# A change to a kernel

A Trainium2 kernel in raw Bass. Each change is traced through the code before it is run; then its result is given, and at the end why.

## The inputs

From the reference program:

~~~python
kernel_name = 'mk_adaln_ffn_d1_seqx_r4_26e5df'
_drawn_inputs = setup_inputs
def setup_inputs(seed: int=0):
    np.random.seed(seed)
    _w = jnp.asarray
    def _rec_inputs():
        import jax
        import jax.numpy as jnp
        _rk = jax.random.key(seed)
        x = -7.109e-05 + 0.9999 * jax.random.normal(jax.random.fold_in(_rk, 1), (128, 64, 1024), jnp.float32)
        _lenS = 64 - jax.random.randint(jax.random.fold_in(_rk, 7), (128,), 0, max(1, 64 // 4) + 1, jnp.int32)
        _lenS2 = 64 - jax.random.randint(jax.random.fold_in(_rk, 8), (128,), 0, max(1, 64 // 4) + 1, jnp.int32)
        itok_B_0_15 = jax.random.randint(jax.random.fold_in(_rk, 11), (128,), 0, 16, jnp.int32)
        return (x, itok_B_0_15)
    x, itok_B_0_15 = _rec_inputs()
    def _L0_cond_setup():
        import jax, jax.numpy as jnp
        import numpy as np
        B, C, T = (64, 64, 1024)
        S, D = (16, 64)
        key = jax.random.key(seed)
        k1, k2, k3 = jax.random.split(key, 3)
        x = jax.random.normal(k1, (B, C, T), dtype=jnp.float32)
        condition = jax.random.randint(k2, (B,), 0, S, dtype=jnp.int64)
        bound = float(np.sqrt(6.0 / C))
        weights = jax.random.uniform(k3, (S, C, D), dtype=jnp.float32, minval=-bound, maxval=bound)
        return {'x': x, 'condition': condition, 'weights': weights}
    _L0_cond_all = _L0_cond_setup()
    _L0_cond_in = {k: v for k, v in _L0_cond_all.items() if k in ('weights',)}
    del _L0_cond_all
    def _L0_ffn_setup():
        import jax, jax.numpy as jnp
        import numpy as np
        BATCH, TOK, DIM, OUT = (4, 512, 1024, 1024)
        E, R, TOP_K = (8, 16, 2)
        SCALING = 16.0 / R
        key = jax.random.key(seed)
        ks = jax.random.split(key, 6)
        return {'x': jax.random.normal(ks[0], (BATCH, TOK, DIM), dtype=jnp.float32), 'W_base': jax.random.normal(ks[1], (OUT, DIM), dtype=jnp.float32) / np.sqrt(DIM), 'b_base': jax.random.normal(ks[2], (OUT,), dtype=jnp.float32) * 0.01, 'W_gate': jax.random.normal(ks[3], (E, DIM), dtype=jnp.float32) * 0.01, 'A': jax.random.normal(ks[4], (E, R, DIM), dtype=jnp.float32) / np.sqrt(DIM), 'B': jax.random.normal(ks[5], (OUT, OUT // OUT * R * 0 + R), dtype=jnp.float32)[None].repeat(E, 0) * 0.0 + jax.random.normal(ks[5], (E, OUT, R), dtype=jnp.float32) * 0.02}
    _L0_ffn_all = _L0_ffn_setup()
    _L0_ffn_in = {k: v for k, v in _L0_ffn_all.items() if k in ('W_base', 'b_base', 'W_gate', 'A', 'B')}
    del _L0_ffn_all
    return {'x': x, 'itok_B_0_15': itok_B_0_15, 'L0_cond_weights': _L0_cond_in['weights'], 'L0_ffn_W_base': _L0_ffn_in['W_base'], 'L0_ffn_b_base': _L0_ffn_in['b_base'], 'L0_ffn_W_gate': _L0_ffn_in['W_gate'], 'L0_ffn_A': _L0_ffn_in['A'], 'L0_ffn_B': _L0_ffn_in['B']}
def setup_inputs(seed=0):
    import zlib
    import numpy as np
    out = dict(_drawn_inputs(seed))
    spreads = {}
    factors = {'L0_ffn_b_base': 8.0}
    for name, (base, spread) in spreads.items():
        noise = np.random.default_rng([zlib.crc32(name.encode()), seed]).standard_normal(out[name].shape)
        drawn = base * np.exp(spread * noise) if base else spread * noise
        out[name] = jnp.asarray(drawn.astype(out[name].dtype))
    for name, factor in factors.items():
        out[name] = (out[name] * factor).astype(out[name].dtype)
    return out
~~~

## The kernel

This version passes the check below.

~~~python
from contextlib import ExitStack
import concourse.bass as bass
from concourse import mybir
F32 = mybir.dt.float32
F32R = mybir.dt.float32r
I32 = mybir.dt.int32
U32 = mybir.dt.uint32
BF16 = mybir.dt.bfloat16
ALU = mybir.AluOpType
ACT = mybir.ActivationFunctionType
P = 128
BANK = 512
BASE_COLS = [226, 218, 290, 290]
X, Y = 0, 1
B11, B21, B22, NT4, T1, T2, T3 = range(7)
A11, A12, A21, A22 = range(4)
WARM_UP = 12
def adaln_ffn(nc, x, x_t, cond, cond_w, w_t, b_t, b_base, out):
    ROWS, T = x.shape
    C, S, D = cond_w.shape
    ER, O = b_t.shape
    COLS = w_t.shape[1]
    HG = COLS - O
    E = HG - ER
    RANK = ER // E
    TILES = ROWS // P
    KT = T // P
    KH = KT // 2
    PAIRS = TILES // 2
    NB = COLS // 4
    base_at = [sum(BASE_COLS[:c]) for c in range(4)]
    H0_AT = BASE_COLS[0]
    EH = ER // 2
    base_in = [0, EH + E, 0, 0]
    assert C == D == P // 2 and ER == P and E == 8 and sum(BASE_COLS) == O and H0_AT + EH == EH + E + BASE_COLS[1] == NB
    with ExitStack() as ctx:
        def sb(name, shape, dt=F32):
            return ctx.enter_context(nc.sbuf_tensor(name, shape, dt))
        def shared(name, other, shape):
            with nc.sbuf_tensor(name, shape, F32) as whole:
                pass
            return whole, sb(other, shape, F32R)
        def psum(name):
            return ctx.enter_context(nc.psum_tensor(name, [P, BANK], F32))
        def sem(name):
            return ctx.enter_context(nc.semaphore(name))
        cond_sb = sb("cond_sb", [1, cond.shape[1]], I32)
        table = sb("table", [P, S, 2, D], F32R)
        w_hi = sb("w_hi", [P, 2, 7, KH, NB], F32R)
        w_sum, w_lo = shared("w_sum", "w_lo", [P, 2, 7, KH, NB])
        b_hi = sb("b_hi", [P, O], F32R)
        b_raw, b_lo = shared("b_raw", "b_lo", [P, O])
        bias = sb("bias", [P, COLS])
        ident = sb("ident", [P, P])
        expert = sb("expert", [P, E])
        with nc.sbuf_tensor("table_raw", [P, S, D], F32) as table_raw:
            pass
        o_a = sb("o_sb0", [P, O])
        with nc.sbuf_tensor("a_hi2", [P, KH, P], F32R) as a21_hi, nc.sbuf_tensor("a_lo2", [P, KH, P], F32R) as a21_lo:
            pass
        o_sb = [o_a, sb("o_sb1", [P, O])]
        with nc.sbuf_tensor("zeros", [P, BANK], BF16) as zeros:
            pass
        hw, hwt_hi = shared("hw", "hwt_hi", [P, P])
        hwt_lo = sb("hwt_lo", [P, P], F32R)
        raw = [sb(f"raw{j}", [P, KH, P]) for j in range(4)]
        a_hi = [a21_hi if j == A21 else sb(f"a_hi{j}", [P, KH, P], F32R) for j in range(4)]
        a_lo = [a21_lo if j == A21 else sb(f"a_lo{j}", [P, KH, P], F32R) for j in range(4)]
        s_hi = [sb(f"s_hi{j}", [P, KH, P], F32R) for j in range(3)]
        s_sum, s_lo = zip(*[shared(f"s_sum{j}", f"s_lo{j}", [P, KH, P]) for j in range(3)])
        mix = [sb(f"mix{t}", [P, 2, P], F32R) for t in range(2)]
        z_hi_a = sb("z_hi0", [P, 2, NB], F32R)
        z_hi_b = sb("z_hi1", [P, 4, NB], F32R)
        z_sum, z_lo = zip(*[shared(f"z_sum{t}", f"z_lo{t}", [P, 4, NB]) for t in range(2)])
        top = sb("top", [P, 8])
        top_at = sb("top_at", [P, 8], U32)
        one = sb("one", [P, 2])
        e = sb("e", [P, 1])
        den = sb("den", [P, 1])
        e_inv = sb("e_inv", [P, 1])
        eq0 = sb("eq0", [P, E])
        ps_a = [psum(f"ps_a{s}") for s in range(2)]
        ps_b = [psum(f"ps_b{s}") for s in range(2)]
        ps_bank = [psum(f"ps_out{c}") for c in range(4)]
        ps_hwt = ps_bank[3][:, 0:P]
        ps_expert, ps_eq1, ps_route = (ps_bank[3][:, P + j * E:P + (j + 1) * E] for j in range(3))
        OUT3 = P + 4 * E
        ps_out = [ps_bank[c][:, 0:NB] for c in range(3)] + [ps_bank[3][:, OUT3:OUT3 + NB]]
        S2_AT, S3_AT, S1_AT = 0, 1, 2
        s2_hi, s2_lo, s2 = s_hi[S2_AT], s_lo[S2_AT], s_sum[S2_AT]
        s3_hi, s3_lo, s3 = s_hi[S3_AT], s_lo[S3_AT], s_sum[S3_AT]
        s1_hi, s1_lo, s1 = s_hi[S1_AT], s_lo[S1_AT], s_sum[S1_AT]
        last_hw, last_hwt_hi, last_hwt_lo = s3[:, 0, :], s3_hi[:, 0, :], s3_hi[:, 1, :]
        GROUPS = ("B11", "B21", "B12", "B22")
        SIDES = ("left", "right")
        s_cond_in = sem("cond_in")
        s_table_in = sem("table_in")
        s_b_in = sem("b_in")
        s_bias_in = sem("bias_in")
        s_w_in = {(g, s): [sem(f"{g}{s}_in{h}") for h in range(2)] for g in GROUPS for s in (X, Y)}
        s_one = sem("one_made")
        s_zeros = sem("zeros_made")
        s_warm = sem("exp_warm")
        s_mix_clear = sem("mix_clear")
        s_ident = sem("ident_made")
        s_iota = sem("iota_made")
        s_table_hi = sem("table_hi_made")
        s_table_lo = sem("table_lo_made")
        s_b_hi = sem("b_hi_made")
        s_b_lo = sem("b_lo_made")
        s_w0_hi = {g: sem(f"{g}_hi_made") for g in GROUPS}
        s_w0_lo = {g: sem(f"{g}_lo_made") for g in GROUPS}
        s_t_sum = {t: sem(f"T{t}_summed") for t in (1, 2, 3, 4)}
        s_t_hi = {t: sem(f"T{t}_hi_made") for t in (1, 2, 3, 4)}
        s_t_lo = {t: sem(f"T{t}_lo_made") for t in (1, 2, 3, 4)}
        s_first = [[sem(f"first_z{t}_{side}") for side in SIDES] for t in range(2)]
        s_b12_used = [sem(f"B12{s}_used") for s in range(2)]
        s_a11_used = sem("pair0_A11_used")
        s_raw_in = [sem(f"raw{j}_in") for j in range(4)]
        s_a_hi = [sem(f"a{j}_hi_ready") for j in range(4)]
        s_a_lo = [sem(f"a{j}_lo_ready") for j in range(4)]
        s_s_sum = {j: sem(f"S{j}_summed") for j in (1, 2, 3, 4)}
        s_s_hi = {j: sem(f"S{j}_hi_ready") for j in (1, 2, 3, 4)}
        s_s_lo = {j: sem(f"S{j}_lo_ready") for j in (1, 2, 3, 4)}
        s_p = {j: sem(f"P{j}_summed") for j in (1, 2, 3, 4, 5, 6, 7)}
        s_p1_out = sem("P1_copied")
        s_u2 = sem("P1_P6_added")
        s_u3 = sem("P1_P6_P7_added")
        s_z_sum = [[sem(f"z{t}_{side}_added") for side in SIDES] for t in range(2)]
        s_z_hi = [[sem(f"z{t}_{side}_hi_ready") for side in SIDES] for t in range(2)]
        s_z_lo = [[sem(f"z{t}_{side}_lo_ready") for side in SIDES] for t in range(2)]
        s_x_in = [sem(f"x_in{t}") for t in range(2)]
        s_seed = [sem(f"out_{side}_seeded") for side in SIDES]
        s_seed_last = sem("last_b_seeded")
        s_x_bias = [sem(f"x{t}_block3_bias_added") for t in range(2)]
        s_bias_clear = sem("bias_clear")
        s_opened = sem("out_banks_opened")
        s_mix_half = [sem(f"mix{t}_half_ready") for t in range(2)]
        s_mix = [sem(f"mix{t}_ready") for t in range(2)]
        s_mixed = [[sem(f"mixed{t}_{side}") for side in SIDES] for t in range(2)]
        s_h = sem("h_copied")
        s_top = sem("top_ready")
        s_top_at = sem("top_at_ready")
        s_expert = sem("expert_in_psum")
        s_eq = sem("eq_ready")
        s_e = sem("exp_ready")
        s_den = sem("den_ready")
        s_e_inv = sem("e_inv_ready")
        s_route = sem("route_ready")
        s_hw = sem("hw_ready")
        s_hwt = sem("hwt_ready")
        s_hwt_hi = sem("hwt_hi_ready")
        s_hwt_lo = sem("hwt_lo_ready")
        s_out_mm = [[sem(f"out{t}_{side}_summed") for side in SIDES] for t in range(2)]
        s_out = [[sem(f"out{t}_{side}_ready") for side in SIDES] for t in range(2)]
        s_stored = [sem(f"stored{t}") for t in range(2)]
        def base(c):
            return slice(base_at[c], base_at[c] + BASE_COLS[c])
        def blocks(p, c):
            return 2 * p + c % 2 + 1
        def upto(p, s):
            return 2 * p - 1 + s
        def base_of(tile, c):
            return tile[:, base_in[c]:base_in[c] + BASE_COLS[c]]
        def block_of(c):
            return slice(c * NB, (c + 1) * NB)
        def ks(h):
            return slice(2 * h, 2 * h + 2)
        def as_f32(tile):
            return tile.bitcast(F32)
        def z_hi(t, c):
            return z_hi_b[:, c] if t else z_hi_a[:, c % 2]
        def pairs(engine, first, step):
            first()
            with engine.Fori(2, PAIRS - 1) as p:
                step(p, False)
            step(PAIRS - 1, True)
        home = {"B11": T1, "B21": NT4, "B12": T3, "B22": T2}
        block = ctx.enter_context(nc.Block())
        @block.sync
        def _(sp):
            w_src = w_t.rearrange("(k p) n -> p k n", p=P)
            def load_w(g, s):
                half, c = {"B11": (0, s), "B21": (1, s), "B12": (0, 2 + s), "B22": (1, 2 + s)}[g]
                for h in range(2):
                    sp.dma_start(w_sum[:, s, home[g], ks(h), :],
                                 w_src[:, half * KH + 2 * h:half * KH + 2 * h + 2, block_of(c)])\
                        .then_inc(s_w_in[g, s][h], 16)
            def load_raw(p, j):
                tile, half = 2 * p + j // 2, j % 2
                src = x_t[tile] if isinstance(tile, int) else \
                    x_t[bass.ds(tile, 1)].rearrange("a p k r -> (a p) k r")
                sp.dma_start(raw[j][:], src[:, half * KH:(half + 1) * KH, :]).then_inc(s_raw_in[j], 16)
            def load_x(p, t):
                sp.dma_start(o_sb[t][:], x[bass.ds((2 * p + t) * P, P), :]).then_inc(s_x_in[t], 16)
            def store(p, t):
                sp.wait_ge(s_out[t][1], blocks(p, 3))
                sp.dma_start(out[bass.ds((2 * p + t) * P, P), :], o_sb[t][:]).then_inc(s_stored[t], 16)
            load_raw(0, A11)
            load_w("B11", X)
            load_raw(0, A21)
            load_w("B11", Y)
            load_raw(0, A12)
            load_w("B21", X)
            load_raw(0, A22)
            load_w("B21", Y)
            load_w("B12", X)
            for b in range(2):
                sp.dma_start(table_raw[b * C:(b + 1) * C], cond_w).then_inc(s_table_in, 16)
            load_w("B12", Y)
            for c in range(4):
                sp.dma_start(base_of(bias[:, block_of(c)], c),
                             b_base[:, base(c)].to_broadcast([P, BASE_COLS[c]])).then_inc(s_bias_in, 16)
            load_w("B22", X)
            sp.wait_ge(s_a_lo[A11], 1)
            load_raw(1, A11)
            sp.wait_ge(s_a_lo[A21], 1)
            load_raw(1, A21)
            load_w("B22", Y)
            sp.wait_ge(s_a_lo[A22], 1)
            load_raw(1, A22)
            sp.dma_start(b_raw[:], b_t).then_inc(s_b_in, 16)
            sp.wait_ge(s_a_lo[A12], 1)
            load_raw(1, A12)
            sp.wait_ge(s_table_lo, 1)
            load_x(0, 0)
            sp.wait_ge(s_b12_used[Y], 1)
            load_x(0, 1)
            def step(p, last, first=False):
                if first:
                    sp.wait_ge(s_a_lo[A11], 2)
                elif not last:
                    sp.wait_ge(s_s_sum[2], p)
                if not last:
                    load_raw(p + 1, A11)
                    load_raw(p + 1, A21)
                store(p - 1, 0)
                if not last:
                    sp.wait_ge(s_a_lo[A22], p + 1)
                    load_raw(p + 1, A22)
                sp.wait_ge(s_stored[0], 16 * p)
                load_x(p, 0)
                if not last:
                    sp.wait_ge(s_s_lo[4], p)
                    load_raw(p + 1, A12)
                store(p - 1, 1)
                sp.wait_ge(s_stored[1], 16 * p)
                load_x(p, 1)
            pairs(sp, lambda: step(1, False, True), step)
            for t, c in ((0, 0), (0, 1), (0, 2), (1, 0), (1, 1), (1, 2), (1, 3), (0, 3)):
                sp.wait_ge(s_out[t][c // 2], blocks(PAIRS - 1, c))
                sp.dma_start(out[(TILES - 2 + t) * P:(TILES - 1 + t) * P, base(c)], o_sb[t][:, base(c)])\
                    .then_inc(s_stored[t], 16)
            sp.wait_ge(s_stored[0], 16 * (PAIRS + 3))
            sp.wait_ge(s_stored[1], 16 * (PAIRS + 3))
        @block.gpsimd
        def _(pool):
            for t in range(2):
                pool.memset(as_f32(mix[t][:]), 0.0).then_inc(s_mix_clear, 1)
            pool.memset(ident[:], 0.0).then_inc(s_mix_clear, 1)
            pool.iota(expert[:], [[1, E]], base=0, channel_multiplier=0,
                      allow_small_or_imprecise_dtypes=True).then_inc(s_iota, 1)
            pool.wait_ge(s_mix_clear, 3)
            pool.affine_select(out=ident[:], in_=ident[:], compare_op=ALU.not_equal, fill=1.0, base=0,
                               pattern=[[-1, P]], channel_multiplier=1).then_inc(s_ident, 1)
            def a_rest(p, j):
                pool.wait_ge(s_a_hi[j], p + 1)
                pool.tensor_tensor(a_lo[j][:], raw[j][:], as_f32(a_hi[j][:]), ALU.subtract).then_inc(s_a_lo[j], 1)
            def s_rest(p, j, whole, hi, lo):
                pool.wait_ge(s_s_hi[j], p)
                pool.tensor_tensor(lo[:], whole, as_f32(hi[:]), ALU.subtract).then_inc(s_s_lo[j], 1)
            def sum_s1(p, early=False):
                pool.wait_ge(s_raw_in[A21], 16 * p + 16)
                pool.wait_ge(s_raw_in[A22], 16 * p + 16)
                if not early:
                    pool.wait_ge(s_p[5], upto(p - 1, Y))
                pool.tensor_tensor(s1[:], raw[A21][:], raw[A22][:], ALU.add).then_inc(s_s_sum[1], 1)
            def sum_s2(p, early=False):
                pool.wait_ge(s_s_sum[1], p)
                if not early:
                    pool.wait_ge(s_p[3], upto(p - 1, Y))
                pool.tensor_tensor(s2[:], s1[:], raw[A11][:],
                                   ALU.subtract).then_inc(s_s_sum[2], 1)
            def sum_s3(p, early=False):
                pool.wait_ge(s_raw_in[A11], 16 * p + 16)
                pool.wait_ge(s_raw_in[A21], 16 * p + 16)
                if not early:
                    pool.wait_ge(s_p[7], upto(p - 1, Y))
                pool.tensor_tensor(s3[:], raw[A11][:], raw[A21][:], ALU.subtract).then_inc(s_s_sum[3], 1)
            def sum_s4(p):
                pool.wait_ge(s_s_sum[2], p)
                pool.wait_ge(s_a_lo[A12], p + 1)
                pool.tensor_tensor(raw[A12][:], raw[A12][:], s2[:], ALU.subtract).then_inc(s_s_sum[4], 1)
            def fetch_mix(p, t):
                for b in range(2):
                    c = pool.value_load(cond_sb[0:1, bass.ds(p * 4 + t * 2 + b, 1)], min_val=0, max_val=S - 1)
                    part = slice(b * C, (b + 1) * C)
                    if b == 1:
                        pool.wait_ge(s_mix_half[t], p + 1)
                    pool.tensor_copy(mix[t][part, :, b * D:(b + 1) * D],
                                     table[part, bass.ds(c, 1), :, :].rearrange("p a h d -> p (a h) d"))\
                        .then_inc((s_mix_half, s_mix)[b][t], 1)
                pool.wait_ge(s_mix[t], p + 1)
            def x_bias(p, t):
                pool.wait_ge(s_x_in[t], 16 * p + 16)
                pool.tensor_tensor(o_sb[t][:, base(3)], o_sb[t][:, base(3)], bias[:, block_of(3)],
                                   ALU.add).then_inc(s_x_bias[t], 1)
            for j in (A11, A21, A12, A22):
                a_rest(0, j)
            sum_s3(1, True)
            s_rest(1, 3, s3[:], s3_hi, s3_lo)
            pool.wait_ge(s_cond_in, 16)
            pool.wait_ge(s_table_lo, 1)
            for t in range(2):
                fetch_mix(0, t)
            sum_s1(1, True)
            sum_s2(1, True)
            a_rest(1, A11)
            s_rest(1, 1, s1[:], s1_hi, s1_lo)
            a_rest(1, A12)
            sum_s4(1)
            s_rest(1, 2, s2[:], s2_hi, s2_lo)
            pool.wait_ge(s_bias_in, 64)
            x_bias(0, 0)
            x_bias(0, 1)
            def step(p, last):
                a_rest(p, A22)
                pool.wait_ge(s_mixed[0][1], blocks(p - 1, 3))
                fetch_mix(p, 0)
                if not last:
                    a_rest(p + 1, A11)
                pool.wait_ge(s_mixed[1][1], blocks(p - 1, 3))
                fetch_mix(p, 1)
                s_rest(p, 4, raw[A12][:], s2_hi, s2_lo)
                x_bias(p, 0)
                if last:
                    x_bias(p, 1)
                    return
                a_rest(p + 1, A12)
                sum_s3(p + 1)
                sum_s1(p + 1)
                s_rest(p + 1, 3, s3[:], s3_hi, s3_lo)
                sum_s2(p + 1)
                sum_s4(p + 1)
                s_rest(p + 1, 2, s2[:], s2_hi, s2_lo)
                s_rest(p + 1, 1, s1[:], s1_hi, s1_lo)
                x_bias(p, 1)
            pairs(pool, lambda: step(1, False), step)
        @block.scalar
        def _(act):
            act.dma_start(cond_sb[:], cond).then_inc(s_cond_in, 16)
            act.wait_ge(s_one, 1)
            act.activation(e[:], one[:, 0:1], ACT.Exp).then_inc(s_warm, 1)
            def a_top(p, j):
                act.wait_ge(s_raw_in[j], 16 * p + 16)
                act.copy(a_hi[j][:], raw[j][:]).then_inc(s_a_hi[j], 1)
            def sum_top(p, j, whole, hi):
                act.wait_ge(s_s_sum[j], p)
                act.copy(hi[:], whole).then_inc(s_s_hi[j], 1)
            def w_top(g, s, h):
                to = {"B11": B11, "B21": B21, "B12": T3, "B22": B22}[g]
                act.wait_ge(s_w_in[g, s][h], 16)
                act.copy(w_hi[:, s, to, ks(h), :], w_sum[:, s, home[g], ks(h), :]).then_inc(s_w0_hi[g], 1)
            def t_top(t, s, at_g):
                act.wait_ge(s_t_sum[t], s + 1)
                act.copy(w_hi[:, s, at_g], w_sum[:, s, at_g]).then_inc(s_t_hi[t], 1)
            def z_top(t, c, whole):
                act.copy(z_hi(t, c), whole).then_inc(s_z_hi[t][c // 2], 1)
            def first_top(t, c):
                act.wait_ge(s_first[t][c // 2], blocks(0, c))
                z_top(t, c, (ps_a, ps_b)[t][c % 2][:, 0:NB])
            def left_top(p, s):
                act.wait_ge(s_p[2], upto(p, s))
                z_top(0, s, ps_a[s][:, 0:NB])
            def added_top(p, t, c):
                act.wait_ge(s_z_sum[t][c // 2], upto(p, c % 2))
                z_top(t, c, z_sum[t][:, c])
            def p1_copy(p, s):
                act.wait_ge(s_p[1], upto(p, s))
                act.copy(z_sum[1][:, s], ps_a[s][:, 0:NB]).then_inc(s_p1_out, 1)
            def seed(p, t, c, first=False):
                if not first:
                    act.wait_ge(s_out[1 - t][c // 2], blocks(p + t - 1, c))
                act.copy(ps_out[c], bias[:, block_of(c)]).then_inc(s_seed[c // 2], 1)
            def exps(i):
                act.wait_ge(s_top, i + 1)
                act.activation(e[:], top[:, 0:1], ACT.Exp, bias=top[:, 1:2], scale=-1.0).then_inc(s_e, 1)
            def hwt_top(i):
                act.wait_ge(s_hwt, i + 1)
                to = last_hwt_hi if isinstance(i, int) and i == TILES - 1 else hwt_hi
                act.copy(to[:], ps_hwt).then_inc(s_hwt_hi, 1)
            a_top(0, A11)
            w_top("B11", X, 0)
            w_top("B11", X, 1)
            a_top(0, A21)
            w_top("B11", Y, 0)
            w_top("B11", Y, 1)
            a_top(0, A12)
            w_top("B21", X, 0)
            w_top("B21", X, 1)
            a_top(0, A22)
            w_top("B21", Y, 0)
            w_top("B21", Y, 1)
            first_top(0, 0)
            w_top("B12", X, 0)
            w_top("B12", X, 1)
            act.wait_ge(s_table_in, 32)
            act.copy(table[:, :, 0, :], table_raw[:]).then_inc(s_table_hi, 1)
            first_top(1, 0)
            w_top("B12", Y, 0)
            w_top("B12", Y, 1)
            first_top(0, 1)
            act.wait_ge(s_bias_clear, 1)
            act.wait_ge(s_opened, WARM_UP)
            act.wait_ge(s_bias_in, 64)
            for c in range(3):
                seed(0, 0, c, True)
            first_top(1, 1)
            w_top("B22", X, 0)
            w_top("B22", X, 1)
            sum_top(1, 3, s3[:], s3_hi)
            t_top(1, X, T1)
            w_top("B22", Y, 0)
            w_top("B22", Y, 1)
            exps(0)
            t_top(1, Y, T1)
            act.wait_ge(s_a11_used, 1)
            a_top(1, A11)
            act.wait_ge(s_b_in, 16)
            act.copy(b_hi[:], b_raw[:]).then_inc(s_b_hi, 1)
            sum_top(1, 1, s1[:], s1_hi)
            hwt_top(0)
            act.wait_ge(s_b12_used[X], 1)
            t_top(3, X, T3)
            act.wait_ge(s_b12_used[Y], 1)
            first_top(0, 2)
            t_top(2, X, T2)
            first_top(0, 3)
            a_top(1, A12)
            t_top(2, Y, T2)
            seed(0, 1, 0)
            seed(0, 1, 1)
            first_top(1, 2)
            sum_top(1, 2, s2[:], s2_hi)
            t_top(3, Y, T3)
            first_top(1, 3)
            exps(1)
            def step(p, last, first=False):
                a_top(p, A22)
                seed(p - 1, 1, 2)
                p1_copy(p, X)
                if first:
                    t_top(4, X, NT4)
                p1_copy(p, Y)
                if not last:
                    a_top(p + 1, A11)
                hwt_top(2 * p - 1)
                act.wait_ge(s_p[6], upto(p, Y))
                sum_top(p, 4, raw[A12][:], s2_hi)
                left_top(p, X)
                seed(p, 0, 0)
                seed(p, 0, 1)
                if first:
                    t_top(4, Y, NT4)
                left_top(p, Y)
                seed(p, 0, 2)
                if not last:
                    a_top(p + 1, A12)
                exps(2 * p)
                if not last:
                    sum_top(p + 1, 3, s3[:], s3_hi)
                    added_top(p, 1, 2)
                    hwt_top(2 * p)
                    sum_top(p + 1, 1, s1[:], s1_hi)
                    added_top(p, 1, 3)
                    added_top(p, 0, 2)
                    seed(p, 1, 0)
                    seed(p, 1, 1)
                    added_top(p, 0, 3)
                    sum_top(p + 1, 2, s2[:], s2_hi)
                    added_top(p, 1, 0)
                    added_top(p, 1, 1)
                    exps(2 * p + 1)
                else:
                    added_top(p, 1, 0)
                    hwt_top(2 * p)
                    added_top(p, 1, 1)
                    act.copy(ps_b[X][:, 0:NB], bias[:, block_of(2)]).then_inc(s_seed_last, 1)
                    added_top(p, 1, 2)
                    seed(p, 1, 0)
                    seed(p, 1, 1)
                    added_top(p, 1, 3)
                    exps(2 * p + 1)
                    added_top(p, 0, 2)
                    hwt_top(TILES - 1)
                    added_top(p, 0, 3)
            pairs(act, lambda: step(1, False, True), step)
        @block.vector
        def _(dve):
            dve.memset(zeros[:], 0.0).then_inc(s_zeros, 1)
            dve.memset(one[:], 1.0).then_inc(s_one, 1)
            dve.memset(bias[:, H0_AT:NB + base_in[1]], 0.0).then_inc(s_bias_clear, 1)
            def w_rest(g, s, h):
                hi, lo = {"B11": (w_hi[:, s, B11], w_lo[:, s, B11]), "B21": (w_hi[:, s, B21], w_lo[:, s, B21]),
                          "B12": (w_hi[:, s, T3], w_hi[:, s, T2]), "B22": (w_hi[:, s, B22], w_lo[:, s, B22])}[g]
                dve.wait_ge(s_w0_hi[g], 2 * s + h + 1)
                dve.tensor_tensor(lo[:, ks(h), :], w_sum[:, s, home[g], ks(h), :], as_f32(hi[:, ks(h), :]),
                                  ALU.subtract).then_inc(s_w0_lo[g], 1)
            def t_sum(t, s, to, one_at, other_at):
                dve.tensor_tensor(w_sum[:, s, to], w_sum[:, s, one_at], w_sum[:, s, other_at],
                                  ALU.subtract).then_inc(s_t_sum[t], 1)
            def t_rest(t, s, at_g):
                dve.wait_ge(s_t_hi[t], s + 1)
                dve.tensor_tensor(w_lo[:, s, at_g], w_sum[:, s, at_g], as_f32(w_hi[:, s, at_g]),
                                  ALU.subtract).then_inc(s_t_lo[t], 1)
            def z_rest(p, t, c, whole):
                dve.wait_ge(s_z_hi[t][c // 2], blocks(p, c))
                dve.tensor_tensor(z_lo[t][:, c], whole, as_f32(z_hi(t, c)), ALU.subtract).then_inc(s_z_lo[t][c // 2], 1)
            def first_rest(t, c):
                z_rest(0, t, c, (ps_a, ps_b)[t][c % 2][:, 0:NB])
            def left_rest(p, s):
                z_rest(p, 0, s, ps_a[s][:, 0:NB])
            def added_rest(p, t, c):
                z_rest(p, t, c, z_sum[t][:, c])
            def add(bank, other, to):
                return dve.tensor_tensor(to, bank[:, 0:NB], other, ALU.add)
            p1 = [z_sum[1][:, s] for s in range(2)]
            u2 = [z_sum[0][:, 2 + s] for s in range(2)]
            u3 = [z_sum[1][:, 2 + s] for s in range(2)]
            def add_u2(p, s):
                dve.wait_ge(s_p1_out, upto(p, s))
                dve.wait_ge(s_p[6], upto(p, s))
                add(ps_b[s], p1[s], u2[s]).then_inc(s_u2, 1)
            def add_u3(p, s):
                dve.wait_ge(s_p[7], upto(p, s))
                add(ps_b[s], p1[s], u3[s]).then_inc(s_u3, 1)
            def add_b_right(p, s):
                dve.wait_ge(s_p[5], upto(p, s))
                dve.wait_ge(s_u3, upto(p, s))
                add(ps_a[s], u3[s], u3[s]).then_inc(s_z_sum[1][1], 1)
            def add_a_right(p, s):
                dve.wait_ge(s_p[3], upto(p, s))
                dve.wait_ge(s_u2, upto(p, s))
                add(ps_a[s], u2[s], u2[s]).then_inc(s_z_sum[0][1], 1)
            def add_b_left(p, s):
                dve.wait_ge(s_p[4], upto(p, s))
                add(ps_b[s], p1[s], p1[s]).then_inc(s_z_sum[1][0], 1)
            def hwt_rest(i):
                dve.wait_ge(s_hwt_hi, i + 1)
                last = isinstance(i, int) and i == TILES - 1
                hi, lo = (last_hwt_hi, last_hwt_lo) if last else (hwt_hi, hwt_lo)
                dve.tensor_tensor(lo[:], ps_hwt, as_f32(hi[:]), ALU.subtract).then_inc(s_hwt_lo, 1)
            def output(p, t, c, bank=None):
                src = base_of(ps_out[c] if bank is None else bank, c)
                if c == 3:
                    dve.wait_ge(s_x_bias[t], p + 1)
                else:
                    dve.wait_ge(s_x_in[t], 16 * p + 16)
                dve.wait_ge(s_out_mm[t][c // 2], blocks(p, c))
                dve.tensor_tensor(o_sb[t][:, base(c)], src, o_sb[t][:, base(c)], ALU.add).then_inc(s_out[t][c // 2], 1)
            def rank_experts(p, t, to=None):
                i = 2 * p + t
                h_at = hw[:] if to is None else to
                logits = ps_out[1][:, EH:EH + E]
                dve.wait_ge(s_mixed[t][0], blocks(p, 1))
                dve.tensor_copy(h_at[:, EH:], ps_out[1][:, 0:EH]).then_inc(s_h, 1)
                dve.max(top[:], logits).then_inc(s_top, 1)
                dve.wait_ge(s_top, i + 1)
                dve.tensor_copy(h_at[:, 0:EH], ps_out[0][:, H0_AT:NB]).then_inc(s_h, 1)
                dve.max_index(top_at[:], top[:], logits).then_inc(s_top_at, 1)
                dve.wait_ge(s_top_at, i + 1)
                for eq, j in ((eq0[:], 0), (ps_eq1, 1)):
                    dve.tensor_tensor(eq, ps_expert, top_at[:, j:j + 1].to_broadcast([P, E]),
                                      ALU.is_equal).then_inc(s_eq, 1)
            def weigh_experts(p, t, to=None):
                i = 2 * p + t
                h_at = hw[:] if to is None else to
                dve.wait_ge(s_e, i + 1)
                dve.tensor_scalar(den[:], e[:], 1.0, None, ALU.add).then_inc(s_den, 1)
                dve.wait_ge(s_eq, 2 * i + 2)
                dve.scalar_tensor_tensor(ps_route, ps_eq1, e[:], eq0[:],
                                         ALU.mult, ALU.add).then_inc(s_route, 1)
                dve.wait_ge(s_den, i + 1)
                dve.reciprocal(e_inv[:], den[:]).then_inc(s_e_inv, 1)
                dve.wait_ge(s_h, 2 * i + 2)
                dve.wait_ge(s_route, i + 1)
                dve.wait_ge(s_e_inv, i + 1)
                dve.scalar_tensor_tensor(h_at.rearrange("p (e r) -> p e r", e=E),
                                         h_at.rearrange("p (e r) -> p e r", e=E), e_inv[:],
                                         ps_route.unsqueeze(2).to_broadcast([P, E, RANK]),
                                         ALU.mult, ALU.mult).then_inc(s_hw, 1)
            for g, s in (("B11", X), ("B11", Y), ("B21", X), ("B21", Y)):
                for h in range(2):
                    w_rest(g, s, h)
            first_rest(0, 0)
            w_rest("B12", X, 0)
            w_rest("B12", X, 1)
            first_rest(1, 0)
            dve.wait_ge(s_table_hi, 1)
            dve.tensor_tensor(table[:, :, 1, :], table_raw[:], as_f32(table[:, :, 0, :]),
                              ALU.subtract).then_inc(s_table_lo, 1)
            w_rest("B12", Y, 0)
            w_rest("B12", Y, 1)
            first_rest(0, 1)
            first_rest(1, 1)
            dve.wait_ge(s_iota, 1)
            dve.tensor_copy(ps_expert, expert[:]).then_inc(s_expert, 1)
            for s in range(2):
                dve.wait_ge(s_w0_lo["B11"], 2 * s + 2)
                dve.wait_ge(s_w0_lo["B12"], 2 * s + 2)
                t_sum(1, s, T1, T3, T1)
            def other_sums(s):
                dve.wait_ge(s_w0_lo["B22"], 2 * s + 2)
                t_sum(3, s, T3, T2, T3)
                dve.wait_ge(s_t_sum[1], s + 1)
                dve.wait_ge(s_t_sum[3], s + 1)
                t_sum(2, s, T2, T2, T1)
                dve.wait_ge(s_t_sum[2], s + 1)
                t_sum(4, s, NT4, NT4, T2)
            w_rest("B22", X, 0)
            w_rest("B22", X, 1)
            other_sums(X)
            dve.wait_ge(s_expert, 1)
            rank_experts(0, 0)
            w_rest("B22", Y, 0)
            w_rest("B22", Y, 1)
            weigh_experts(0, 0)
            other_sums(Y)
            dve.wait_ge(s_b_hi, 1)
            dve.tensor_tensor(b_lo[:], b_raw[:], as_f32(b_hi[:]), ALU.subtract).then_inc(s_b_lo, 1)
            hwt_rest(0)
            first_rest(0, 2)
            output(0, 0, 0)
            output(0, 0, 1)
            first_rest(0, 3)
            dve.wait_ge(s_t_sum[4], 1)
            t_rest(2, X, T2)
            first_rest(1, 2)
            output(0, 0, 2)
            dve.wait_ge(s_t_sum[4], 2)
            t_rest(2, Y, T2)
            first_rest(1, 3)
            output(0, 0, 3)
            rank_experts(0, 1)
            t_rest(3, X, T3)
            weigh_experts(0, 1)
            def step(p, last, first=False):
                hwt_rest(2 * p - 1)
                if first:
                    t_rest(3, Y, T3)
                add_u2(p, X)
                output(p - 1, 1, 0)
                add_u2(p, Y)
                output(p - 1, 1, 1)
                left_rest(p, X)
                output(p - 1, 1, 2)
                output(p - 1, 1, 3)
                left_rest(p, Y)
                if first:
                    t_rest(1, X, T1)
                add_u3(p, X)
                rank_experts(p, 0)
                add_u3(p, Y)
                weigh_experts(p, 0)
                if first:
                    t_rest(1, Y, T1)
                    t_rest(4, X, NT4)
                    t_rest(4, Y, NT4)
                if not last:
                    add_b_right(p, X)
                    added_rest(p, 1, 2)
                    hwt_rest(2 * p)
                    add_b_right(p, Y)
                    added_rest(p, 1, 3)
                    add_a_right(p, X)
                    output(p, 0, 0)
                    added_rest(p, 0, 2)
                    output(p, 0, 1)
                    add_a_right(p, Y)
                    added_rest(p, 0, 3)
                    add_b_left(p, X)
                    added_rest(p, 1, 0)
                    output(p, 0, 2)
                    add_b_left(p, Y)
                    output(p, 0, 3)
                    added_rest(p, 1, 1)
                    rank_experts(p, 1)
                    weigh_experts(p, 1)
                else:
                    add_b_left(p, X)
                    added_rest(p, 1, 0)
                    hwt_rest(2 * p)
                    add_b_left(p, Y)
                    added_rest(p, 1, 1)
                    add_b_right(p, X)
                    output(p, 0, 0)
                    output(p, 0, 1)
                    added_rest(p, 1, 2)
                    add_b_right(p, Y)
                    added_rest(p, 1, 3)
                    rank_experts(p, 1, last_hw)
                    add_a_right(p, X)
                    weigh_experts(p, 1, last_hw)
                    added_rest(p, 0, 2)
                    add_a_right(p, Y)
                    hwt_rest(TILES - 1)
                    added_rest(p, 0, 3)
                    output(p, 0, 2)
                    output(p, 1, 0)
                    output(p, 1, 1)
                    output(p, 1, 2, ps_b[X])
                    output(p, 1, 3, ps_b[Y])
                    output(p, 0, 3)
            pairs(dve, lambda: step(1, False, True), step)
        @block.tensor
        def _(pe):
            def product(bank, hi, lo, s, g, opens, halfway=None):
                u_hi, u_lo = w_hi[:, s, g], w_lo[:, s, g]
                for k in range(KH):
                    if k == KH // 2 and halfway:
                        halfway()
                    for q, (a, w) in enumerate(((hi, u_hi), (hi, u_lo), (lo, u_hi))):
                        mm = pe.matmul(bank[s][:, 0:NB], a[:, k, :], w[:, k, :],
                                       start=(opens and k == 0 and q == 0),
                                       stop=(k == KH - 1 and q == 2), skip_group_check=not opens)
                return mm
            def mix_block(p, t, c, bank=None):
                pe.wait_ge(s_z_lo[t][c // 2], blocks(p, c))
                pe.wait_ge(s_mix[t], p + 1)
                if c == 3:
                    pe.wait_ge(s_hwt_lo, 2 * p + t + 1)
                elif c == 2:
                    pe.wait_ge(s_seed[1] if bank is None else s_seed_last, 2 * p + t + 1 if bank is None else 1)
                else:
                    pe.wait_ge(s_seed[0], blocks(2 * p + t, c))
                for q, (m, z) in enumerate(((0, z_hi(t, c)), (0, z_lo[t][:, c]), (1, z_hi(t, c)))):
                    mm = pe.matmul(ps_out[c] if bank is None else bank[:, 0:NB], mix[t][:, m, :], z,
                                   start=(c == 3 and q == 0), stop=(q == 2), skip_group_check=True)
                mm.then_inc(s_mixed[t][c // 2], 1)
            def turn_hw(i):
                pe.wait_ge(s_hw, i + 1)
                source = last_hw if isinstance(i, int) and i == TILES - 1 else hw[:]
                pe.transpose(ps_hwt, source, ident[:]).then_inc(s_hwt, 1)
            def lora(t, c, bank=None, last=False):
                h_hi, h_lo = (last_hwt_hi, last_hwt_lo) if last else (hwt_hi, hwt_lo)
                to = base_of(ps_out[c] if bank is None else bank, c)
                for q, (h, b) in enumerate(((h_hi, b_hi), (h_hi, b_lo), (h_lo, b_hi))):
                    mm = pe.matmul(to, h[:], b[:, base(c)], start=False, stop=(q == 2), skip_group_check=True)
                mm.then_inc(s_out_mm[t][c // 2], 1)
            pe.wait_ge(s_zeros, 1)
            for j in range(WARM_UP):
                pe.matmul(ps_bank[j % 4][:], zeros[:, 0:P], zeros[:], start=True, stop=True).then_inc(s_opened, 1)
            def first_product(t, half, g, s, halfway=None):
                u_hi, u_lo = {"B11": (w_hi[:, s, B11], w_lo[:, s, B11]), "B21": (w_hi[:, s, B21], w_lo[:, s, B21]),
                              "B12": (w_hi[:, s, T3], w_hi[:, s, T2]), "B22": (w_hi[:, s, B22], w_lo[:, s, B22])}[g]
                a, bank = 2 * t + half, (ps_a, ps_b)[t][s]
                pe.wait_ge(s_a_lo[a], 1)
                for k in range(KH):
                    if k == KH // 2 and halfway:
                        halfway()
                    if k % 2 == 0:
                        pe.wait_ge(s_w0_lo[g], 2 * s + k // 2 + 1)
                    for q, (u, v) in enumerate(((a_hi, u_hi), (a_hi, u_lo), (a_lo, u_hi))):
                        mm = pe.matmul(bank[:, 0:NB], u[a][:, k, :], v[:, k, :],
                                       start=(half == 0 and k == 0 and q == 0),
                                       stop=(half == 1 and k == KH - 1 and q == 2))
                return mm
            for s in range(2):
                for t in range(2):
                    first_product(t, 0, "B11", s)
            for s in range(2):
                for t in range(2):
                    first_product(t, 1, "B21", s).then_inc(s_first[t][0], 1)
            pe.wait_ge(s_z_lo[0][0], blocks(0, 0))
            first_product(0, 0, "B12", X)
            pe.wait_ge(s_z_lo[1][0], blocks(0, 0))
            first_product(1, 0, "B12", X).then_inc(s_b12_used[X], 1)
            mix_block(0, 0, 0)
            pe.wait_ge(s_z_lo[0][0], blocks(0, 1))
            first_product(0, 0, "B12", Y).then_inc(s_a11_used, 1)
            mix_block(0, 0, 1)
            pe.wait_ge(s_z_lo[1][0], blocks(0, 1))
            first_product(1, 0, "B12", Y).then_inc(s_b12_used[Y], 1)
            first_product(0, 1, "B22", X).then_inc(s_first[0][1], 1)
            pe.wait_ge(s_ident, 1)
            turn_hw(0)
            first_product(0, 1, "B22", Y).then_inc(s_first[0][1], 1)
            pe.wait_ge(s_b_lo, 1)
            pe.wait_ge(s_hwt_lo, 1)
            lora(0, 0)
            lora(0, 1)
            first_product(1, 1, "B22", X).then_inc(s_first[1][1], 1)
            mix_block(0, 0, 2)
            lora(0, 2)
            first_product(1, 1, "B22", Y).then_inc(s_first[1][1], 1)
            mix_block(0, 0, 3)
            lora(0, 3)
            mix_block(0, 1, 0)
            def step(p, last, first=False):
                pe.wait_ge(s_a_lo[A11], p + 1)
                product(ps_a, a_hi[A11], a_lo[A11], X, B11, True, lambda: mix_block(p - 1, 1, 1)).then_inc(s_p[1], 1)
                product(ps_a, a_hi[A11], a_lo[A11], Y, B11, True).then_inc(s_p[1], 1)
                mix_block(p - 1, 1, 2)
                if first:
                    pe.wait_ge(s_t_lo[2], 1)
                pe.wait_ge(s_s_lo[2], p)
                product(ps_b, s2_hi, s2_lo, X, T2, True).then_inc(s_p[6], 1)
                turn_hw(2 * p - 1)
                if first:
                    pe.wait_ge(s_t_lo[2], 2)
                product(ps_b, s2_hi, s2_lo, Y, T2, True).then_inc(s_p[6], 1)
                mix_block(p - 1, 1, 3)
                pe.wait_ge(s_hwt_lo, 2 * p)
                lora(1, 0)
                lora(1, 1)
                pe.wait_ge(s_p1_out, upto(p, X))
                pe.wait_ge(s_a_lo[A12], p + 1)
                product(ps_a, a_hi[A12], a_lo[A12], X, B21, False).then_inc(s_p[2], 1)
                lora(1, 2)
                lora(1, 3)
                pe.wait_ge(s_p1_out, upto(p, Y))
                product(ps_a, a_hi[A12], a_lo[A12], Y, B21, False).then_inc(s_p[2], 1)
                if first:
                    pe.wait_ge(s_t_lo[3], 1)
                pe.wait_ge(s_s_lo[3], p)
                pe.wait_ge(s_u2, upto(p, X))
                product(ps_b, s3_hi, s3_lo, X, T3, False).then_inc(s_p[7], 1)
                mix_block(p, 0, 0)
                if first:
                    pe.wait_ge(s_t_lo[3], 2)
                pe.wait_ge(s_u2, upto(p, Y))
                product(ps_b, s3_hi, s3_lo, Y, T3, False, lambda: mix_block(p, 0, 1)).then_inc(s_p[7], 1)
                def p4(s, halfway=None):
                    if first:
                        pe.wait_ge(s_t_lo[4], s + 1)
                    pe.wait_ge(s_u3, upto(p, s))
                    product(ps_b, a_hi[A22], a_lo[A22], s, NT4, False, halfway).then_inc(s_p[4], 1)
                def p5(s, halfway=None):
                    if first:
                        pe.wait_ge(s_t_lo[1], s + 1)
                    product(ps_a, s1_hi, s1_lo, s, T1, True, halfway).then_inc(s_p[5], 1)
                def p3(s):
                    pe.wait_ge(s_z_sum[1][1], upto(p, s))
                    product(ps_a, s2_hi, s2_lo, s, B22, False).then_inc(s_p[3], 1)
                if not last:
                    pe.wait_ge(s_s_lo[1], p)
                    p5(X)
                    p5(Y, lambda: turn_hw(2 * p))
                    pe.wait_ge(s_s_lo[4], p)
                    p3(X)
                    pe.wait_ge(s_hwt_lo, 2 * p + 1)
                    lora(0, 0)
                    lora(0, 1)
                    p3(Y)
                    pe.wait_ge(s_a_lo[A22], p + 1)
                    p4(X)
                    mix_block(p, 0, 2)
                    lora(0, 2)
                    p4(Y)
                    mix_block(p, 0, 3)
                    lora(0, 3)
                    mix_block(p, 1, 0)
                else:
                    pe.wait_ge(s_a_lo[A22], p + 1)
                    p4(X)
                    p4(Y, lambda: turn_hw(2 * p))
                    pe.wait_ge(s_s_lo[1], p)
                    p5(X)
                    pe.wait_ge(s_hwt_lo, 2 * p + 1)
                    lora(0, 0)
                    lora(0, 1)
                    p5(Y)
                    mix_block(p, 1, 0)
                    mix_block(p, 1, 1)
                    pe.wait_ge(s_s_lo[4], p)
                    p3(X)
                    mix_block(p, 1, 2, ps_b[X])
                    p3(Y)
                    turn_hw(TILES - 1)
                    mix_block(p, 1, 3, ps_b[Y])
                    mix_block(p, 0, 2)
            pairs(pe, lambda: step(1, False, True), step)
            lora(0, 2)
            pe.wait_ge(s_hwt_lo, TILES)
            lora(1, 0, last=True)
            lora(1, 1, last=True)
            lora(1, 2, ps_b[X], True)
            mix_block(PAIRS - 1, 0, 3)
            lora(0, 3)
            lora(1, 3, ps_b[Y], True)
def kernel(x, itok_B_0_15, L0_cond_weights, L0_ffn_W_base, L0_ffn_b_base, L0_ffn_W_gate, L0_ffn_A, L0_ffn_B):
    import numpy as np
    import concourse.bacc as bacc
    from concourse.bass_utils import run_bass_kernel_spmd
    batches, channels, t = x.shape
    experts, rank, _ = L0_ffn_A.shape
    o = L0_ffn_W_base.shape[0]
    rows = np.reshape(x, (batches * channels, t))
    n0 = BASE_COLS[0]
    w_rows = [L0_ffn_W_base[:n0], np.reshape(L0_ffn_A, (experts * rank, t)), L0_ffn_W_gate, L0_ffn_W_base[n0:]]
    arrays = {
        "x": rows,
        "x_t": np.transpose(np.reshape(rows, (-1, P, t // P, P)), (0, 3, 2, 1)),
        "cond": np.reshape(itok_B_0_15, (1, batches)),
        "cond_w": np.transpose(L0_cond_weights, (1, 0, 2)),
        "w_t": np.transpose(np.concatenate(w_rows)),
        "b_t": np.reshape(np.transpose(L0_ffn_B, (0, 2, 1)), (experts * rank, o)),
        "b_base": np.reshape(L0_ffn_b_base, (1, o)),
    }
    nc = bacc.Bacc("TRN2", target_bir_lowering=False, num_devices=1)
    ins, args = {}, []
    for name, a in arrays.items():
        a = np.ascontiguousarray(a)
        ins[f"in_{name}"] = a
        args.append(nc.dram_tensor(f"in_{name}", a.shape, mybir.dt.from_np(a.dtype), kind="ExternalInput").ap())
    out = nc.dram_tensor("out_x", (batches * channels, o), F32, kind="ExternalOutput").ap()
    adaln_ffn(nc, *args, out)
    r = run_bass_kernel_spmd(nc, [ins], core_ids=[0])
    return np.reshape(r.results[0]["out_x"], (batches, channels, o))
~~~

## The check

Each version is built for the chip and then run in the instruction-level simulator with its race detector on. The run must end, and the outputs must be finite and agree with the reference within bounds. A version can fail by a data race, a semaphore race, a deadlock, NaN or inf, wrong values, a read of memory that it has not written, or a refusal by the build. The simulator fills memory that was never written with NaN and refuses most reads of bytes that still belong to an earlier tile. The race detector takes semaphore waits and drains, with what follows from them, as order. Queue order serves between TensorE's matmuls and transposes, except in the row-tile case below; on another engine it does not order a compute instruction's write after an earlier compute instruction's read, whatever the distance. It also counts as data races, when nothing orders them, two engines on one PSUM bank and 32-partition quadrant, reads included; two matmuls from different row tiles of one tiling mode into one bank and quadrant; and two Pool instructions in which different Q7 cores both read or both write the same 16 partitions, the cores being counted from each operand's start partition. A wait on an engine's compute instruction covers its earlier compute instructions. Most reads of SBUF or PSUM bytes last written under another tensor's name are refused, padding included.

## Change 1, to the kernel above

~~~diff
--- before.py
+++ after.py
@@ -307,14 +307,14 @@
                                    ALU.add).then_inc(s_x_bias[t], 1)
             for j in (A11, A21, A12, A22):
                 a_rest(0, j)
-            sum_s3(1, True)
-            s_rest(1, 3, s3[:], s3_hi, s3_lo)
             pool.wait_ge(s_cond_in, 16)
             pool.wait_ge(s_table_lo, 1)
             for t in range(2):
                 fetch_mix(0, t)
+            sum_s3(1, True)
             sum_s1(1, True)
             sum_s2(1, True)
+            s_rest(1, 3, s3[:], s3_hi, s3_lo)
             a_rest(1, A11)
             s_rest(1, 1, s1[:], s1_hi, s1_lo)
             a_rest(1, A12)
@@ -418,16 +418,16 @@
             first_top(1, 1)
             w_top("B22", X, 0)
             w_top("B22", X, 1)
-            sum_top(1, 3, s3[:], s3_hi)
-            t_top(1, X, T1)
             w_top("B22", Y, 0)
             w_top("B22", Y, 1)
+            t_top(1, X, T1)
             exps(0)
-            t_top(1, Y, T1)
+            sum_top(1, 3, s3[:], s3_hi)
+            act.wait_ge(s_b_in, 16)
+            act.copy(b_hi[:], b_raw[:]).then_inc(s_b_hi, 1)
             act.wait_ge(s_a11_used, 1)
             a_top(1, A11)
-            act.wait_ge(s_b_in, 16)
-            act.copy(b_hi[:], b_raw[:]).then_inc(s_b_hi, 1)
+            t_top(1, Y, T1)
             sum_top(1, 1, s1[:], s1_hi)
             hwt_top(0)
             act.wait_ge(s_b12_used[X], 1)
@@ -605,7 +605,7 @@
             first_rest(1, 1)
             dve.wait_ge(s_iota, 1)
             dve.tensor_copy(ps_expert, expert[:]).then_inc(s_expert, 1)
-            for s in range(2):
+            def first_sum(s):
                 dve.wait_ge(s_w0_lo["B11"], 2 * s + 2)
                 dve.wait_ge(s_w0_lo["B12"], 2 * s + 2)
                 t_sum(1, s, T1, T3, T1)
@@ -617,18 +617,20 @@
                 t_sum(2, s, T2, T2, T1)
                 dve.wait_ge(s_t_sum[2], s + 1)
                 t_sum(4, s, NT4, NT4, T2)
+            first_sum(X)
             w_rest("B22", X, 0)
             w_rest("B22", X, 1)
-            other_sums(X)
             dve.wait_ge(s_expert, 1)
             rank_experts(0, 0)
             w_rest("B22", Y, 0)
             w_rest("B22", Y, 1)
             weigh_experts(0, 0)
-            other_sums(Y)
+            other_sums(X)
             dve.wait_ge(s_b_hi, 1)
             dve.tensor_tensor(b_lo[:], b_raw[:], as_f32(b_hi[:]), ALU.subtract).then_inc(s_b_lo, 1)
             hwt_rest(0)
+            first_sum(Y)
+            other_sums(Y)
             first_rest(0, 2)
             output(0, 0, 0)
             output(0, 0, 1)
@@ -781,9 +783,8 @@
             mix_block(0, 0, 1)
             pe.wait_ge(s_z_lo[1][0], blocks(0, 1))
             first_product(1, 0, "B12", Y).then_inc(s_b12_used[Y], 1)
-            first_product(0, 1, "B22", X).then_inc(s_first[0][1], 1)
             pe.wait_ge(s_ident, 1)
-            turn_hw(0)
+            first_product(0, 1, "B22", X, lambda: turn_hw(0)).then_inc(s_first[0][1], 1)
             first_product(0, 1, "B22", Y).then_inc(s_first[0][1], 1)
             pe.wait_ge(s_b_lo, 1)
             pe.wait_ge(s_hwt_lo, 1)
~~~

### Trace

1. Hunks in order.
- Pool: `sum_s3(1, True)` moves behind `fetch_mix(0, t)`, and `s_rest(1, 3, ...)` behind `sum_s2(1, True)`. Touches raw[A11], raw[A21], s3, s3_lo, `s_s_sum[3]`, `s_s_lo[3]`.
- ACT: both `w_top("B22", Y, h)` precede `t_top(1, X, T1)`. `sum_top(1, 3)` goes after `exps(0)`, the b_hi copy before `a_top(1, A11)`, and `t_top(1, Y, T1)` after it.
- DVE: the loop over s becomes `first_sum(s)`. `first_sum(X)` stays, `other_sums(X)` moves behind `weigh_experts(0, 0)`, and `first_sum(Y)`, `other_sums(Y)` come after `hwt_rest(0)`. Touches w_sum slots T1, T2, T3, NT4 and `s_t_sum`.
- PE: `turn_hw(0)` runs halfway through `first_product(0, 1, "B22", X)`. Touches ps_hwt in bank 3, `s_hw`, `s_hwt`.

2. Pool. Could the refill of raw[A11] overtake the later `sum_s3(1)`? In step(1) SP waits `s_a_lo[A11]` >= 2 before `load_raw(2, A11)` and `load_raw(2, A21)`. `a_rest(1, A11)` makes the 2 and still stands after sum_s3, sum_s1 and sum_s2, so its wait covers their reads. The refill is ordered.

3. Pool's wait at `s_rest(1, 3)` is `s_s_hi[3]` >= 1, from ACT's `sum_top(1, 3)`, now behind `exps(0)`. `exps(0)` waits `s_top` >= 1, from `rank_experts(0, 0)`, which waits `s_mixed[0][0]` >= 2. PE's `mix_block(0, 0, 1)` wants `s_mix[0]` >= 1, produced by `fetch_mix(0, 0)`, which precedes that Pool wait. It also wants `s_seed[0]` >= 2 and `s_z_lo[0][0]` >= 2, both made earlier on ACT and DVE. This chain runs.

4. ACT and DVE up to the weights. `t_top(1, X, T1)` waits `s_t_sum[1]` >= 1, given by `first_sum(X)` before any B22 work on DVE. `w_rest("B22", X, h)` waits `s_w0_hi["B22"]` at 1 and 2, and the Y pair waits at 3 and 4. All four copies are issued on ACT before `t_top(1, X, T1)`. `weigh_experts(0, 0)` waits `s_e` >= 1 from `exps(0)`, which is reachable.

5. `other_sums(X)`: `s_w0_lo["B22"]` >= 2 is already met; a wait on that later w_rest covers t_sum(1, X)'s read of slot T3 before t_sum(3, X) writes it. The next waits are `s_t_sum[1]` >= 1, `s_t_sum[3]` >= 1 and `s_t_sum[2]` >= 1, all made locally. Afterwards `s_t_sum[1]` is 1, since only `t_sum(1, ...)` raises it.

6. b path. ACT's copy waits `s_b_in` >= 16. SP issues that DMA after Pool's pair-0 `a_rest` calls, which precede everything moved. `s_b_hi` reaches 1 and b_lo is made. `a_top(1, A11)` waits `s_a11_used` >= 1, given by PE after the B12 Y product, before turn_hw(0), so it passes.

7. PE. `turn_hw(0)` waits `s_hw` >= 1 from `weigh_experts(0, 0)`, reachable by step 4. The product accumulates in ps_a[0] while the transpose writes bank 3, a separate bank, so the partial sum is untouched. `s_hwt` becomes 1.

8. Does ACT get to `hwt_top(0)`? Its order is now `a_top(1, A11)`, `t_top(1, Y, T1)`, `sum_top(1, 1)`, `hwt_top(0)`. `t_top(1, Y, T1)` runs `act.wait_ge(s_t_sum[t], s + 1)` with s = 1, hence `s_t_sum[1]` >= 2. The value is 1. The second increment belongs to `first_sum(Y)`.

9. DVE before `first_sum(Y)` runs `hwt_rest(0)`: `dve.wait_ge(s_hwt_hi, i + 1)`, hence >= 1. `s_hwt_hi` is raised only in `hwt_top`, whose first call is `hwt_top(0)` on ACT, behind the wait of step 8. ACT waits for DVE's `first_sum(Y)`, and DVE waits for ACT's `hwt_top(0)`. Each engine takes its instructions in order, so neither passes. Before the change both t_sum(1) calls came well before `hwt_rest(0)`.

10. Remaining place, `first_sum(Y)` then `other_sums(Y)`. t_sum(1, Y) reads slot T3. t_sum(3, Y) writes T3 after only `s_w0_lo["B22"]` >= 4, an increment now older than that read. That write-after-read on DVE has nothing ordering it, but it lies behind the blocked wait of step 9 and is not reached.

11. Weighing: the ACT/DVE cycle is certain on every schedule, needs no particular timing and occurs in the prologue. The unordered T3 write of step 10 comes later in program order. The forecast is a hang, with ACT at `s_t_sum[1]` >= 2 and DVE at `s_hwt_hi` >= 1.

Verdict before the run: it deadlocks (chance of passing: 2 in 100).

### Result

The version deadlocked.

~~~text
DeadlockException: Deadlock detected!
simulate(): machine quiescent with 23 timeline(s) still parked — deadlock:
  core 0 I-1060: parked on SemWait { wait: SyncWait { sync_type: semaphore, id: 231, ant_name: Some("hwt_hi_ready"), wait_mode: sem_ge_imm, wait_value: Some(1), wait_reg: None }, receive_overhead_ns: 7 }
  core 0 I-1753: parked on SemWait { wait: SyncWait { sync_type: semaphore, id: 232, ant_name: Some("hwt_lo_ready"), wait_mode: sem_ge_imm, wait_value: Some(1), wait_reg: None }, receive_overhead_ns: 29 }
  core 0 I-319: parked on SemWait { wait: SyncWait { sync_type: semaphore, id: 173, ant_name: Some("S1_hi_ready"), wait_mode: sem_ge_imm, wait_value: Some(1), wait_reg: None }, receive_overhead_ns: 35 }
[cut]
~~~

## Trying a fix

Steps 8 and 9: hwt_hi at 1 is DVE's `hwt_rest(0)`; hwt_lo at 1 (PE) and S1_hi at 1 (Pool) wait behind the cycle. ACT's line is cut. Moving `first_sum(Y)` before `w_rest("B22", Y, 0)` frees ACT and cures step 10's T3 write through `s_w0_lo["B22"]` >= 4.

~~~diff
--- before.py
+++ after.py
@@ -623,4 +623,5 @@
             dve.wait_ge(s_expert, 1)
             rank_experts(0, 0)
+            first_sum(Y)
             w_rest("B22", Y, 0)
             w_rest("B22", Y, 1)
@@ -630,5 +631,4 @@
             dve.tensor_tensor(b_lo[:], b_raw[:], as_f32(b_hi[:]), ALU.subtract).then_inc(s_b_lo, 1)
             hwt_rest(0)
-            first_sum(Y)
             other_sums(Y)
             first_rest(0, 2)
~~~

`first_sum(Y)` needs only B11 and B12 remainders made earlier on DVE, so `s_t_sum[1]` reaches 2 before `hwt_rest(0)` and ACT can reach `hwt_top(0)`. The fourth B22 increment now follows the T3 read, which orders the later T3 write. Counts and memory stay unchanged. The remaining risk is a fault in the moved Pool work or the halfway transpose that the deadlock hid; their waits trace clean. Chance of passing: 92 in 100.

The patched version passed the check.

The pass confirms that the cycle is gone; it does not test the T3 order alone, and the patched version was not run on a chip. The patch cures the deadlock. It gives up the change's deferral of `first_sum(Y)` behind `weigh_experts(0, 0)`, `other_sums(X)` and `hwt_rest(0)`. Another place is ACT: `t_top(1, Y, T1)` behind `hwt_top(0)`, with `other_sums` waiting on `s_t_sum[1]` before `t_sum(3, ...)`; that version was not run.

## Why change 1 failed

The rule comes from the code, and the message agrees with it on DVE's half of the cycle; ACT's half is read from the code, its line being cut: each engine takes its instructions in order, so a wait whose increment lies behind it in a cycle never clears.

A chip would hang too (not run): the Trainium skill's debugging-hangs page names an unsatisfiable set of semaphore waits as a cause.

The trace in hindsight. The verdict of a deadlock was right. Steps 8 and 9 decided it, with the two values that close the cycle: `s_t_sum[1]` is 1 against 2, and `s_hwt_hi` is 0 against 1.

Step 10 named a missing order, which the deadlocked run did not report. In the patched version the read of T3 by `t_sum(1, Y)` comes before the fourth B22 increment, so the wait before `t_sum(3, Y)` covers it. The two printed runs neither confirm nor refute that missing order as a race of its own.

To carry over. When a producer such as `first_sum(Y)` moves behind a wait on another engine, find every consumer of its semaphore there and check that none stands before the instruction that satisfies that wait, counting the semaphore's value at that point. The cycle may also pass through a third engine, so follow the waits there too.
